# Reload waits for the query, key and value buffers shared by the later batches

A Trainium2 kernel in raw Bass, reviewed for correctness before it was run.

## The reference

~~~python
import numpy as np
import jax
import jax.numpy as jnp
def _softmax(x, axis=-1):
    return jax.nn.softmax(x, axis=axis)
def _gelu(x):
    return jax.nn.gelu(x, approximate=True)
def _silu(x):
    return jax.nn.silu(x)
def _sigmoid(x):
    return jax.nn.sigmoid(x)
def _layernorm(x, axis=-1, eps=1e-05):
    m = jnp.mean(x, axis=axis, keepdims=True)
    v = jnp.var(x, axis=axis, keepdims=True)
    return (x - m) / jnp.sqrt(v + eps)
def _scatter_add(tgt, idx, src, axis=0):
    return tgt.at[idx].add(src)
def _segment_sum(src, seg, n):
    return jax.ops.segment_sum(src, seg, n)
kernel_name = 'mk_xattn_ffn_d1_seqx_r8_5beb38'
def setup_inputs(seed: int=0):
    np.random.seed(seed)
    _w = jnp.asarray
    def _rec_inputs():
        import jax
        import jax.numpy as jnp
        _rk = jax.random.key(seed)
        x = -0.0003929 + 0.9999 * jax.random.normal(jax.random.fold_in(_rk, 1), (4, 256, 512), jnp.float32)
        _lenS = 256 - jax.random.randint(jax.random.fold_in(_rk, 7), (4,), 0, max(1, 256 // 4) + 1, jnp.int32)
        _lenS2 = 64 - jax.random.randint(jax.random.fold_in(_rk, 8), (4,), 0, max(1, 64 // 4) + 1, jnp.int32)
        _ctx_1024P = jax.random.normal(jax.random.fold_in(_rk, 11), (4, 16, 128), jnp.float32)
        _ctx_1024c = jax.random.dirichlet(jax.random.fold_in(_rk, 511), 0.3 * jnp.ones((16,), jnp.float32), (4, 64))
        _ctx_1024t = jnp.einsum('bsk,bkd->bsd', _ctx_1024c, _ctx_1024P)
        _ctx_1024t = _ctx_1024t * jax.lax.rsqrt(jnp.mean(jnp.square(_ctx_1024t)) + 1e-12) * 0.953939
        ctx_1024 = -1.39393e-06 + 0.999914 * (_ctx_1024t + 0.3 * jax.random.normal(jax.random.fold_in(_rk, 611), (4, 64, 128), jnp.float32))
        _validS = jnp.arange(256)[None, :] < _lenS[:, None]
        _validS2 = jnp.arange(64)[None, :] < _lenS2[:, None]
        _causal = jnp.tril(jnp.ones((256, 256), dtype=bool))
        mask_SxS2_ff0 = jnp.where(jnp.ones((256, 64), dtype=bool), 0.0, -1000000000.0).astype(jnp.float32)
        return (x, ctx_1024, mask_SxS2_ff0)
    x, ctx_1024, mask_SxS2_ff0 = _rec_inputs()
    def _L0_xattn_setup():
        import math
        import jax, jax.numpy as jnp
        import numpy as np
        N_HEADS = 32
        N_KV_HEADS = 8
        N_REP = N_HEADS // N_KV_HEADS
        HEAD_DIM = 512 // N_HEADS
        key = jax.random.key(seed)
        kq, kk, kv = jax.random.split(key, 3)
        B, S, T = (2, 256, 256)
        q = jax.random.normal(kq, (B, S, N_HEADS * HEAD_DIM), dtype=jnp.float32)
        k = jax.random.normal(kk, (B, T, N_KV_HEADS * HEAD_DIM), dtype=jnp.float32)
        v = jax.random.normal(kv, (B, T, N_KV_HEADS * HEAD_DIM), dtype=jnp.float32)
        mask = jnp.zeros((S, T), dtype=jnp.float32)
        return {'q': q, 'k': k, 'v': v, 'start_pos': 0, 'mask': mask}
    _L0_xattn_all = _L0_xattn_setup()
    _L0_xattn_in = {k: v for k, v in _L0_xattn_all.items() if k in ()}
    del _L0_xattn_all
    def _L0_ffn_setup():
        import jax, jax.numpy as jnp
        import numpy as np
        BS = 128
        FP8_MAX = 448.0
        def act_quant(x):
            T, K = x.shape
            xb = x.reshape(T, K // BS, BS)
            amax = jnp.max(jnp.abs(xb), axis=-1)
            scale = amax / FP8_MAX + 1e-12
            xq = (xb / scale[:, :, None]).reshape(T, K)
            return (xq, scale)
        def linear_dsv3(x, wq, w_scale):
            T, K = x.shape
            N = wq.shape[0]
            xq, xs = act_quant(x)
            xdq = (xq.reshape(T, K // BS, BS) * xs[:, :, None]).reshape(T, K)
            wdq = (wq.reshape(N // BS, BS, K // BS, BS) * w_scale[:, None, :, None]).reshape(N, K)
            return xdq @ wdq.T
        key = jax.random.key(seed)
        ks = jax.random.split(key, 4)
        DIM, INTER = (512, 1792)
        def make_qweight(k, n, m):
            w = jax.random.normal(k, (n, m), dtype=jnp.float32) * 0.02
            wb = w.reshape(n // BS, BS, m // BS, BS)
            amax = jnp.max(jnp.abs(wb), axis=(1, 3))
            scale = amax / FP8_MAX + 1e-12
            wq = (wb / scale[:, None, :, None]).reshape(n, m)
            return (wq, scale)
        x = jax.random.normal(ks[0], (2, 128, DIM), dtype=jnp.float32)
        w1, w1_scale = make_qweight(ks[1], INTER, DIM)
        w3, w3_scale = make_qweight(ks[2], INTER, DIM)
        w2, w2_scale = make_qweight(ks[3], DIM, INTER)
        return {'x': x, 'w1': w1, 'w1_scale': w1_scale, 'w3': w3, 'w3_scale': w3_scale, 'w2': w2, 'w2_scale': w2_scale}
    _L0_ffn_all = _L0_ffn_setup()
    _L0_ffn_in = {k: v for k, v in _L0_ffn_all.items() if k in ('w1', 'w1_scale', 'w3', 'w3_scale', 'w2', 'w2_scale')}
    del _L0_ffn_all
    return {'x': x, 'ctx_1024': ctx_1024, 'mask_SxS2_ff0': mask_SxS2_ff0, 'L0_ffn_w1': _L0_ffn_in['w1'], 'L0_ffn_w1_scale': _L0_ffn_in['w1_scale'], 'L0_ffn_w3': _L0_ffn_in['w3'], 'L0_ffn_w3_scale': _L0_ffn_in['w3_scale'], 'L0_ffn_w2': _L0_ffn_in['w2'], 'L0_ffn_w2_scale': _L0_ffn_in['w2_scale']}
def reference(x, ctx_1024, mask_SxS2_ff0, L0_ffn_w1, L0_ffn_w1_scale, L0_ffn_w3, L0_ffn_w3_scale, L0_ffn_w2, L0_ffn_w2_scale):
    import jax
    import jax.numpy as jnp
    def _L0_xattn_ref(q, k, v, start_pos, mask):
        import math
        import jax, jax.numpy as jnp
        import numpy as np
        N_HEADS = 32
        N_KV_HEADS = 8
        N_REP = N_HEADS // N_KV_HEADS
        HEAD_DIM = 512 // N_HEADS
        b, s, _ = q.shape
        t = k.shape[1]
        xq = q.reshape(b, s, N_KV_HEADS, N_REP, HEAD_DIM)
        xk = k.reshape(b, t, N_KV_HEADS, HEAD_DIM)
        xv = v.reshape(b, t, N_KV_HEADS, HEAD_DIM)
        scores = jnp.einsum('bsgrd,btgd->bgrst', xq, xk) / math.sqrt(HEAD_DIM)
        scores = scores + mask
        probs = jax.nn.softmax(scores.astype(jnp.float32), axis=-1).astype(q.dtype)
        out = jnp.einsum('bgrst,btgd->bsgrd', probs, xv)
        return out.reshape(b, s, N_HEADS * HEAD_DIM)
    def _L0_ffn_ref(x, w1, w1_scale, w3, w3_scale, w2, w2_scale):
        import jax, jax.numpy as jnp
        import numpy as np
        BS = 128
        FP8_MAX = 448.0
        def act_quant(x):
            T, K = x.shape
            xb = x.reshape(T, K // BS, BS)
            amax = jnp.max(jnp.abs(xb), axis=-1)
            scale = amax / FP8_MAX + 1e-12
            xq = (xb / scale[:, :, None]).reshape(T, K)
            return (xq, scale)
        def linear_dsv3(x, wq, w_scale):
            T, K = x.shape
            N = wq.shape[0]
            xq, xs = act_quant(x)
            xdq = (xq.reshape(T, K // BS, BS) * xs[:, :, None]).reshape(T, K)
            wdq = (wq.reshape(N // BS, BS, K // BS, BS) * w_scale[:, None, :, None]).reshape(N, K)
            return xdq @ wdq.T
        B, S, D = x.shape
        xf = x.reshape(-1, D)
        g = linear_dsv3(xf, w1, w1_scale)
        u = linear_dsv3(xf, w3, w3_scale)
        h = jax.nn.silu(g) * u
        y = linear_dsv3(h, w2, w2_scale)
        return y.reshape(B, S, D)
    x = x + _L0_xattn_ref(_layernorm(x, axis=-1), ctx_1024, ctx_1024, 0, mask_SxS2_ff0)
    x = x + _L0_ffn_ref(_layernorm(x, axis=-1), L0_ffn_w1, L0_ffn_w1_scale, L0_ffn_w3, L0_ffn_w3_scale, L0_ffn_w2, L0_ffn_w2_scale)
    return x
_drawn_inputs = setup_inputs
def setup_inputs(seed=0):
    import zlib
    import numpy as np
    out = dict(_drawn_inputs(seed))
    spreads = {'mask_SxS2_ff0': (0.0, 0.649)}
    factors = {'L0_ffn_w1_scale': 8.0, 'L0_ffn_w3_scale': 8.0, 'L0_ffn_w2_scale': 8.0}
    for name, (base, spread) in spreads.items():
        noise = np.random.default_rng([zlib.crc32(name.encode()), seed]).standard_normal(out[name].shape)
        drawn = base * np.exp(spread * noise) if base else spread * noise
        out[name] = jnp.asarray(drawn.astype(out[name].dtype))
    for name, factor in factors.items():
        out[name] = (out[name] * factor).astype(out[name].dtype)
    return out
~~~

## The kernel before

This version failed with a data race:

~~~text
RaceCondition: Single-core race (core 0)
WRITE(keys0) without proper synchronization with prior op READ(keys0) which is PE instruction #372, but this WRITE is only synchronized with PE instructions through #358. The current op is SDMA packets on HWDGE queue of SP (qSPDynamicHW) engines 0,1,2,3,4,5,6,7,8,9,10,11,12,13,14,15 (#39 on engine 0).
Prior Instruction I-877 :  PE Matmult out=[dt.float32@bank6_set:[[512, 128], [1, 256]]] in=[dt.float32@xc0_set+768:[[1024, 128], [1, 256]], dt.float32@keys0_set+1792:[[2048, 128], [1, 128]]] start_tensor_calc=False stop_tensor_calc=True tile_size=(128, 128) tile_position=(0, 0) 
Current Instruction I-115 :  SP DMACopy wait:S[s_done]>=16 out=[dt.float32@keys0_set:[[2048, 128], [1, 2048]]] in=[dt.float32@kd_dram_set+786432:[[2048, 128], [1, 2048]]] queue=qSPDynamicHW mode=Copy oob_is_err=True cce_op=AluOpType.bypass single_packet=False ant_dge_precooked=True  update:S[in_k0]+=16
~~~

~~~python
from contextlib import ExitStack
import numpy as np
import concourse.bass as bass
from concourse import mybir
F32 = mybir.dt.float32
F32R = mybir.dt.float32r
I32 = mybir.dt.int32
ALU = mybir.AluOpType
ACT = mybir.ActivationFunctionType
AX = mybir.AxisListType
P = 128
B, S, T, D, INTER = 4, 256, 64, 512, 1792
OCTS = D // P
GROUPS = 8
HALVES = T // 32
TB = S // 32
BLOCK = 2 * S
CHUNKS = INTER // P
STEPS = CHUNKS // 2
SLOTS = 3 * STEPS
UNITS = 3 * CHUNKS
RING = 7
STAGE = 3
AHEAD = 3
SEEDS = 3
EPS = 1e-5
RSQRT_MAGIC = float(0x5F3759DF)
class Schedule:
    def __init__(self, front, lead, back, values, octet, mean1, var1, mean2, var2):
        self.front, self.lead, self.back, self.values, self.octet = front, lead, back, values, octet
        self.mean1, self.var1, self.mean2, self.var2 = mean1, var1, mean2, var2
    def group(self, slot, shift):
        return self.front.index(slot - shift) if slot - shift in self.front else None
ALONE = [Schedule([4, 5, 6, 7, 8, 9, 10, 11], 1, 1, 1, 2, 1, 3, 15, 17),
         Schedule([12, 13, 14, 15, 16, 17, 18, 19], 1, 1, 1, 2, 5, 7, 22, 24)]
ALONE_SLOTS = 25
FIRST_UNITS = [13, 14, 15]
BESIDE = Schedule([5, 6, 8, 9, 11, 12, 14, 15], 0, 1, 2, 2, 1, 3, 18, 20)
def build(nc, xq, xr, kd, vd, mask, sel, scales, w1, w3, w2, out):
    with ExitStack() as ctx:
        def sb(name, shape, dt=F32):
            return ctx.enter_context(nc.sbuf_tensor(name, shape, dt))
        def sem(name):
            return ctx.enter_context(nc.semaphore(name))
        x_q = [sb(f"x_q{k}", [P, OCTS, S]) for k in range(2)]
        res = [sb(f"res{k}", [P, OCTS, BLOCK]) for k in range(2)]
        xn_hi = [sb(f"xn_hi{k}", [P, OCTS, BLOCK], F32R) for k in range(2)]
        xn_lo = [sb(f"xn_lo{k}", [P, OCTS, BLOCK], F32R) for k in range(2)]
        keys = [sb(f"keys{k}", [P, GROUPS * HALVES, P]) for k in range(2)]
        values_ = [sb(f"values_{k}", [P, GROUPS * HALVES, P]) for k in range(2)]
        mask_raw = sb("mask_raw", [P, S])
        mask_split = sb("mask_split", [P, S], F32R)
        sel_raw = sb("sel_raw", [P, HALVES + 1, P])
        sel_r = sb("sel_r", [P, HALVES, P], F32R)
        ones = sb("ones", [P, P])
        zeros = sb("zeros", [P, BLOCK], mybir.dt.bfloat16)
        fsum = sb("fsum", [P, 2, S])
        fsum1 = sb("fsum1", [P, S])
        xc = [sb(f"xc{k}", [P, OCTS, S]) for k in range(3)]
        xsq = sb("xsq", [P, OCTS, S])
        var8 = sb("var8", [P, TB])
        shifted = sb("shifted", [P, TB], I32)
        rs8 = sb("rs8", [P, TB])
        newton = sb("newton", [P, TB])
        rstd = sb("rstd", [P, S])
        max16 = sb("max16", [P, HALVES, TB])
        max8 = sb("max8", [P, TB])
        max_rows = sb("max_rows", [P, S])
        max_pair = sb("max_pair", [P, 2, S])
        shifted_s = sb("shifted_s", [P, 2, HALVES, S])
        e = sb("e", [P, 2, HALVES, S])
        sum16 = sb("sum16", [P, 2, HALVES, TB])
        sum8 = sb("sum8", [P, 2, 2, TB])
        inv8 = sb("inv8", [P, 2, TB])
        inv_rows = sb("inv_rows", [P, S])
        att = sb("att", [P, 2, S])
        w_raw = sb("w_raw", [P, STAGE, 4, P])
        w_hi = sb("w_hi", [P, RING, 4, P], F32R)
        w_lo = sb("w_lo", [P, RING, 4, P], F32R)
        scl = sb("scl", [P, CHUNKS + 1, 3, 4])
        th = sb("th", [P, BLOCK])
        tg = sb("tg", [P, BLOCK])
        h = sb("h", [P, 2, BLOCK])
        h_hi = sb("h_hi", [P, 2, BLOCK], F32R)
        h_lo = sb("h_lo", [P, 2, BLOCK], F32R)
        bank = [ctx.enter_context(nc.psum_tensor(f"bank{k}", [P, BLOCK], F32)) for k in range(8)]
        y_ps, g_ps, u_ps = bank[0:4], bank[4], bank[5]
        mean_alone, mean_beside = bank[2][:, 0:S], bank[7][:, S:2 * S]
        s_alone, a_alone = [bank[6], g_ps, bank[0], bank[1]], [bank[7], u_ps]
        s_beside, a_beside = bank[6], bank[7]
        in_const = sem("in_const")
        in_scl = sem("in_scl")
        in_xq = [sem(f"in_xq{k}") for k in range(2)]
        in_xr = [sem(f"in_xr{k}") for k in range(B)]
        in_k = [sem(f"in_k{k}") for k in range(2)]
        in_v = [sem(f"in_v{k}") for k in range(2)]
        in_w = [sem(f"in_w{k}") for k in range(STAGE)]
        out_done = sem("out_done")
        const_set = sem("const_set")
        const_act = sem("const_act")
        mask_done = sem("mask_done")
        scl_done = sem("scl_done")
        dve_link = sem("dve_link")
        ln_sum = sem("ln_sum")
        ln_stat = sem("ln_stat")
        ln_xc = sem("ln_xc")
        ln_sq = sem("ln_sq")
        ln_rstd = sem("ln_rstd")
        ln_xn = sem("ln_xn")
        ln_xn_pool = sem("ln_xn_pool")
        s_done = sem("s_done")
        max_done = sem("max_done")
        s_shifted = sem("s_shifted")
        s_taken = sem("s_taken")
        e_done = sem("e_done")
        e_summed = sem("e_summed")
        pv_done = sem("pv_done")
        a_taken = sem("a_taken")
        res_done = sem("res_done")
        xn_hi_done = sem("xn_hi_done")
        xn_lo_done = sem("xn_lo_done")
        wd_up_done = sem("wd_up_done")
        wd_down_done = sem("wd_down_done")
        w_hi_done = sem("w_hi_done")
        w_lo_done = sem("w_lo_done")
        g_done = sem("g_done")
        u_done = sem("u_done")
        y_step = sem("y_step")
        th_done = sem("th_done")
        tg_done = sem("tg_done")
        h_done = sem("h_done")
        h_hi_done = sem("h_hi_done")
        h_lo_done = sem("h_lo_done")
        y_taken = sem("y_taken")
        GU0, Y0 = 1, 2
        XN0 = 1
        LINKS = 2 * (1 + 1 + 4 + 3 * SEEDS + 1 + 1) + GROUPS * 4 + OCTS * 2
        def norm(b, which):
            return 2 * which + b if isinstance(b, int) and b < 2 else 2 * b + which
        def chunk(blk, i, j):
            return CHUNKS * blk + STEPS * i + j
        def unit_ahead(blk, i, slot):
            u = UNITS * blk + SLOTS * i + slot + AHEAD
            return u, not (isinstance(u, int) and u >= 2 * UNITS)
        block = ctx.enter_context(nc.Block())
        @block.sync
        def _(sp):
            def load_query(b):
                if b >= 2:
                    sp.wait_ge(ln_xc, norm(b - 2 if b == 2 else b - 1, 0) + 1)
                sp.dma_start(x_q[b % 2 if b < 2 else 0][:, :, :], xq[b, :, :, :])\
                  .then_inc(in_xq[b % 2 if b < 2 else 0], 16)
            def load_keys(b):
                if b >= 2:
                    sp.wait_ge(s_done, GROUPS * (b - 1))
                k = b if b < 2 else 0
                sp.dma_start(keys[k][:, :, :], kd[b, :, :, :]).then_inc(in_k[k], 16)
            def load_values(b):
                if b >= 2:
                    sp.wait_ge(pv_done, GROUPS * (b - 1))
                k = b if b < 2 else 0
                sp.dma_start(values_[k][:, :, :], vd[b, :, :, :]).then_inc(in_v[k], 16)
            def load_residual(b):
                sp.dma_start(res[b // 2][:, :, (b % 2) * S:(b % 2 + 1) * S], xr[b, :, :, :])\
                  .then_inc(in_xr[b], 16)
            def load_unit(u):
                n, kind = u % UNITS // 3, u % 3
                if u >= STAGE:
                    sp.wait_ge(w_lo_done, u - STAGE + 1)
                sp.dma_start(w_raw[:, u % STAGE, :, :], [w1, w3, w2][kind][n, :, :, :])\
                  .then_inc(in_w[u % STAGE], 16)
            def store_block(blk):
                for o in range(OCTS):
                    sp.wait_ge(y_taken, OCTS * blk + o + 1)
                    sp.dma_start(out[blk, :, o, :], res[blk][:, o, :]).then_inc(out_done, 16)
            load_query(0)
            sp.dma_start(mask_raw[:, :], mask).then_inc(in_const, 16)
            sp.dma_start(sel_raw[:, :, :], sel).then_inc(in_const, 16)
            load_keys(0)
            load_query(1)
            load_values(0)
            load_residual(0)
            load_keys(1)
            load_values(1)
            load_residual(1)
            sp.dma_start(scl[:, :, :, :], scales).then_inc(in_scl, 16)
            for u in range(AHEAD):
                load_unit(u)
            load_residual(2)
            load_residual(3)
            load_query(2)
            load_keys(2)
            load_values(2)
            for u in range(AHEAD, 2 * UNITS):
                load_unit(u)
                if u == SLOTS:
                    load_query(3)
                    load_keys(3)
                    load_values(3)
                if u == UNITS + 2 * STAGE:
                    store_block(0)
            store_block(1)
            sp.wait_ge(out_done, 16 * 2 * OCTS)
        @block.tensor
        def _(pe):
            def stat_alone(b, which, src):
                if norm(b, which) > 0:
                    pe.wait_ge(ln_rstd, norm(b, which))
                for o in range(OCTS):
                    last = pe.matmul(mean_alone, ones[:, :], src[:, o, :], start=(o == 0), stop=(o == OCTS - 1))
                last.then_inc(ln_stat, 1)
            def stat_beside(count):
                pe.wait_ge(ln_sum, count)
                pe.matmul(mean_beside, ones[:, :], fsum1[:, :], start=True, stop=True).then_inc(ln_stat, 1)
            def score_products(dst, kb, g):
                for half in range(HALVES):
                    d = dst[:, half * S:(half + 1) * S]
                    pe.matmul(d, sel_r[:, half, :], mask_split[:, :], start=True, stop=False)
                    last = pe.matmul(d, keys[kb][:, HALVES * g + half, :], xc[kb][:, g // 2, :], start=False, stop=True)
                last.then_inc(s_done, 1)
            def value_products(dst, kb, g):
                for half in range(HALVES):
                    last = pe.matmul(dst[:, 0:S], values_[kb][:, HALVES * g + half, :], e[:, g % 2, half, :],
                                     start=(g % 2 == 0 and half == 0), stop=(g % 2 == 1 and half == HALVES - 1))
                last.then_inc(pv_done, 1)
            def attention_alone(b, slot):
                plan = ALONE[b]
                if slot == plan.mean1:
                    pe.wait_ge(in_xq[b], 16)
                    stat_alone(b, 0, x_q[b])
                if slot == plan.var1:
                    pe.wait_ge(ln_sq, norm(b, 0) + 1)
                    stat_alone(b, 0, xsq)
                g = plan.group(slot, -plan.lead)
                if g is not None:
                    n = GROUPS * b + g
                    if g == 0:
                        pe.wait_ge(const_act, 2)
                        pe.wait_ge(mask_done, 1)
                        pe.wait_ge(in_k[b], 16)
                        pe.wait_ge(ln_xn, norm(b, 0) + 1)
                        pe.wait_ge(ln_xn_pool, norm(b, 0) + 1)
                    if n >= 4:
                        pe.wait_ge(e_done, n - 3)
                    score_products(s_alone[n % 4], b, g)
                g = plan.group(slot, plan.values)
                if g is not None:
                    o = OCTS * b + g // 2
                    if g == 0:
                        pe.wait_ge(in_v[b], 16)
                    if g % 2 == 0 and o >= 2:
                        pe.wait_ge(a_taken, o - 1)
                    pe.wait_ge(e_done, GROUPS * b + g + 1)
                    value_products(a_alone[o % 2], b, g)
                g = plan.group(slot, 0)
                if g is not None:
                    n = GROUPS * b + g
                    pe.wait_ge(max_done, n + 1)
                    pe.matmul(s_alone[n % 4][:, :].rearrange("p (h s) -> p h s", h=HALVES), sel_raw[:, HALVES, :],
                              max_pair[:, n % 2, :].unsqueeze(1).broadcast_to([P, HALVES, S]),
                              start=False, stop=True, skip_group_check=True).then_inc(s_shifted, 1)
                if slot == plan.mean2:
                    pe.wait_ge(res_done, OCTS * b + OCTS)
                    stat_alone(b, 1, res[0][:, :, S * b:S * b + S])
                if slot == plan.var2:
                    pe.wait_ge(ln_sq, norm(b, 1) + 1)
                    stat_alone(b, 1, xsq)
            def attention_beside(i, slot):
                plan = BESIDE
                if slot == plan.mean1:
                    stat_beside(4 * i + 1)
                if slot == plan.var1:
                    stat_beside(4 * i + 2)
                g = plan.group(slot, -plan.lead)
                if g is not None:
                    if g == 0:
                        pe.wait_ge(in_k[0], 16 * i + 32)
                        pe.wait_ge(ln_xn, norm(2 + i, 0) + 1)
                    pe.wait_ge(e_done, GROUPS * (2 + i) + g)
                    score_products(s_beside, 0, g)
                g = plan.group(slot, plan.values)
                if g is not None:
                    if g == 0:
                        pe.wait_ge(in_v[0], 16 * i + 32)
                    if g % 2 == 0:
                        pe.wait_ge(a_taken, OCTS * (2 + i) + g // 2)
                    pe.wait_ge(e_done, GROUPS * (2 + i) + g + 1)
                    value_products(a_beside, 0, g)
                if slot == plan.mean2:
                    stat_beside(4 * i + 3)
                if slot == plan.var2:
                    stat_beside(4 * i + 4)
            def hidden_half(blk, i, j, kind):
                n, ring = chunk(blk, i, j), (3 * j + kind) % RING
                pe.wait_ge(w_hi_done, 3 * n + kind + 1)
                pe.wait_ge(w_lo_done, 3 * n + kind + 1)
                if j > 0:
                    pe.wait_ge([tg_done, h_done][kind], n)
                dst = [g_ps, u_ps][kind]
                for o in range(OCTS):
                    hi, lo = xn_hi[blk][:, o, :], xn_lo[blk][:, o, :]
                    pe.matmul(dst[:, :], w_hi[:, ring, o, :], hi, start=(o == 0), stop=False)
                    pe.matmul(dst[:, :], w_hi[:, ring, o, :], lo, start=False, stop=False)
                    last = pe.matmul(dst[:, :], w_lo[:, ring, o, :], hi, start=False, stop=(o == OCTS - 1))
                last.then_inc([g_done, u_done][kind], 1)
            def output_step(blk, i, j):
                n, ring = chunk(blk, i, j), (3 * j + 2) % RING
                pe.wait_ge(w_hi_done, 3 * n + 3)
                pe.wait_ge(w_lo_done, 3 * n + 3)
                pe.wait_ge(h_hi_done, n + 1)
                pe.wait_ge(h_lo_done, n + 1)
                hi, lo = h_hi[:, j % 2, :], h_lo[:, j % 2, :]
                for o in range(OCTS):
                    y = y_ps[o][:, :]
                    pe.matmul(y, w_hi[:, ring, o, :], hi, start=False, stop=False, skip_group_check=True)
                    pe.matmul(y, w_hi[:, ring, o, :], lo, start=False, stop=False, skip_group_check=True)
                    last = pe.matmul(y, w_lo[:, ring, o, :], hi, start=False, stop=False, skip_group_check=True)
                last.then_inc(y_step, 1)
            def seed(blk):
                for o in range(OCTS):
                    z = pe.matmul(y_ps[o][:, :], zeros[:, 0:P], zeros[:, :], start=True, stop=True,
                                  skip_group_check=True)
                    if blk == 0:
                        z.then_inc([y_step, y_step, g_done, u_done][o], 1)
            def ffn(blk, i, attend):
                for j in range(STEPS):
                    hidden_half(blk, i, j, 0)
                    if attend:
                        attention_beside(i, 3 * j)
                    hidden_half(blk, i, j, 1)
                    if attend:
                        attention_beside(i, 3 * j + 1)
                    if j > 0:
                        output_step(blk, i, j - 1)
                    if attend:
                        attention_beside(i, 3 * j + 2)
                output_step(blk, i, STEPS - 1)
            pe.wait_ge(const_set, 1)
            for slot in range(ALONE_SLOTS):
                attention_alone(0, slot)
                attention_alone(1, slot)
            pe.wait_ge(xn_hi_done, 2)
            pe.wait_ge(xn_lo_done, 2 + XN0)
            seed(0)
            with pe.Fori(0, 2) as i:
                ffn(0, i, True)
            pe.wait_ge(xn_hi_done, 4)
            pe.wait_ge(xn_lo_done, 4 + XN0)
            pe.wait_ge(y_taken, OCTS)
            seed(1)
            with pe.Fori(0, 2) as i:
                ffn(1, i, False)
        @block.vector
        def _(dve):
            links = [0, 0]
            def step(ins):
                links[1] += 1
                ins.then_inc(dve_link, 1)
                return links[0] + links[1]
            def link(ins):
                dve.wait_ge(dve_link, step(ins))
            def octet_sums(src):
                link(dve.tensor_tensor(fsum[:, :, :], src[:, 0:2, :], src[:, 2:4, :], ALU.add))
                dve.tensor_tensor(fsum1[:, :], fsum[:, 0, :], fsum[:, 1, :], ALU.add).then_inc(ln_sum, 1)
            def centre(b, which, dst, src, mean_ps):
                dve.wait_ge(ln_stat, 2 * norm(b, which) + 1)
                if which == 1:
                    dve.wait_ge(xn_lo_done, b + XN0)
                dve.tensor_tensor(dst[:, :, :], src, mean_ps.unsqueeze(1).broadcast_to([P, OCTS, S]),
                                  ALU.subtract).then_inc(ln_xc, 1)
            def inverse_deviation(b, which, scale, alone):
                mean_ps = mean_alone if alone else mean_beside
                dve.wait_ge(ln_stat, 2 * norm(b, which) + 2)
                link(dve.tensor_reduce(var8[:, :], mean_ps.rearrange("p (a b) -> p a b", b=32), AX.X, ALU.max,
                                       apply_transpose=True))
                link(dve.tensor_scalar(var8[:, :], var8[:, :], EPS, None, ALU.add))
                link(dve.tensor_scalar(shifted[:, :], var8[:, :].bitcast(I32), 1, None, ALU.logical_shift_right))
                link(dve.tensor_scalar(rs8[:, :].bitcast(I32), shifted[:, :], -1.0, RSQRT_MAGIC,
                                       ALU.mult, ALU.add))
                for _ in range(SEEDS):
                    link(dve.scalar_tensor_tensor(out=newton[:, :], in0=rs8[:, :], scalar=-0.5, in1=rs8[:, :],
                                                  op0=ALU.mult, op1=ALU.mult))
                    link(dve.tensor_tensor(newton[:, :], newton[:, :], var8[:, :], ALU.mult))
                    link(dve.scalar_tensor_tensor(out=rs8[:, :], in0=newton[:, :], scalar=1.5, in1=rs8[:, :],
                                                  op0=ALU.add, op1=ALU.mult))
                link(dve.tensor_scalar(rs8[:, :], rs8[:, :], scale, None, ALU.mult))
                if alone and norm(b, which) > 0:
                    dve.wait_ge(ln_xn_pool, norm(b, which))
                rows = dve.transpose(rstd[:, :].rearrange("p (a b) -> p a b", b=32),
                                     rs8[:, :].unsqueeze(2).broadcast_to([P, TB, 32]))
                if alone:
                    rows.then_inc(ln_rstd, 1)
                    dve.wait_ge(ln_rstd, norm(b, which) + 1)
                else:
                    link(rows)
            def normalise(dst, octets):
                dve.tensor_tensor(dst[:, 0:octets, :], dst[:, 0:octets, :],
                                  rstd[:, :].unsqueeze(1).broadcast_to([P, octets, S]), ALU.mult).then_inc(ln_xn, 1)
            def maxima(scores):
                return step(dve.tensor_reduce(max16[:, :, :].rearrange("p h j -> p (h j)"),
                                              scores.rearrange("p (a b) -> p a b", b=32), AX.X, ALU.max,
                                              apply_transpose=True))
            def sums(b, g):
                dve.wait_ge(e_done, GROUPS * b + g + 1)
                return step(dve.tensor_reduce(sum16[:, g % 2, :, :].rearrange("p h j -> p (h j)"),
                                              e[:, g % 2, :, :].rearrange("p h (a b) -> p (h a) b", b=32), AX.X,
                                              ALU.add, apply_transpose=True))
            def add_halves(g):
                dve.tensor_tensor(sum8[:, g // 2 % 2, g % 2, :], sum16[:, g % 2, 0, :], sum16[:, g % 2, 1, :],
                                  ALU.add).then_inc(e_summed, 1)
            def inverse_sums(b, o):
                dve.wait_ge(e_summed, GROUPS * b + 2 * o + 2)
                return step(dve.reciprocal(inv8[:, :, :].rearrange("p g j -> p (g j)"),
                                           sum8[:, o % 2, :, :].rearrange("p g j -> p (g j)")))
            def divide(b, o, count, src):
                dve.wait_ge(dve_link, count)
                link(dve.transpose(inv_rows[:, :].rearrange("p (a g b) -> p a g b", g=2, b=16),
                                   inv8[:, :, :].rearrange("p g j -> p j g").unsqueeze(3)
                                   .broadcast_to([P, TB, 2, 16])))
                dve.wait_ge(pv_done, GROUPS * b + 2 * o + 2)
                dve.tensor_tensor(att[:, o % 2, :], src[:, 0:S], inv_rows[:, :], ALU.mult).then_inc(a_taken, 1)
            def attention_alone(b, slot):
                plan = ALONE[b]
                if slot == plan.mean1:
                    centre(b, 0, xc[b], x_q[b][:, :, :], mean_alone)
                if slot == plan.var1:
                    inverse_deviation(b, 0, 0.25, True)
                    normalise(xc[b], OCTS // 2)
                gf, gb, go = plan.group(slot, 0), plan.group(slot, plan.back), plan.group(slot, plan.octet)
                if gf is not None:
                    n = GROUPS * b + gf
                    dve.wait_ge(s_done, n + 1)
                    reduced = maxima(s_alone[n % 4][:, :])
                if gb is not None:
                    summed = sums(b, gb)
                if gf is not None:
                    dve.wait_ge(dve_link, reduced)
                    if n > 0:
                        dve.wait_ge(max_done, n)
                    reduced = step(dve.tensor_tensor(max8[:, :], max16[:, 0, :], max16[:, 1, :], ALU.max))
                if gb is not None:
                    dve.wait_ge(dve_link, summed)
                    add_halves(gb)
                if gf is not None:
                    dve.wait_ge(dve_link, reduced)
                    if n >= 2:
                        dve.wait_ge(s_shifted, n - 1)
                    dve.transpose(max_pair[:, n % 2, :].rearrange("p (a b) -> p a b", b=32),
                                  max8[:, :].unsqueeze(2).broadcast_to([P, TB, 32])).then_inc(max_done, 1)
                if go is not None and go % 2 == 1:
                    o = go // 2
                    inverted = inverse_sums(b, o)
                    if OCTS * b + o >= 2:
                        dve.wait_ge(res_done, OCTS * b + o - 1)
                    divide(b, o, inverted, a_alone[o % 2])
                if slot == plan.mean2:
                    centre(b, 1, xc[2], res[0][:, :, S * b:S * b + S], mean_alone)
                if slot == plan.var2:
                    inverse_deviation(b, 1, 1.0, True)
                    normalise(xc[2], OCTS // 2)
            def attention_beside(i, slot):
                b, plan = 2 + i, BESIDE
                stream = res[1][:, :, bass.ds(S * i, S)]
                if slot == plan.mean1 - 1:
                    dve.wait_ge(in_xq[0], 16 * i + 32)
                    octet_sums(x_q[0][:, :, :])
                if slot == plan.mean1:
                    centre(b, 0, xc[0], x_q[0][:, :, :], mean_beside)
                if slot == plan.var1 - 1:
                    dve.wait_ge(ln_sq, norm(b, 0) + 1)
                    octet_sums(xsq[:, :, :])
                if slot == plan.var1:
                    inverse_deviation(b, 0, 0.25, False)
                    normalise(xc[0], OCTS)
                g = plan.group(slot, 0)
                if g is not None:
                    dve.wait_ge(s_done, GROUPS * b + g + 1)
                    dve.wait_ge(dve_link, maxima(s_beside[:, :]))
                    link(dve.tensor_tensor(max8[:, :], max16[:, 0, :], max16[:, 1, :], ALU.max))
                    link(dve.transpose(max_rows[:, :].rearrange("p (a b) -> p a b", b=32),
                                       max8[:, :].unsqueeze(2).broadcast_to([P, TB, 32])))
                    dve.tensor_tensor(shifted_s[:, g % 2, :, :], s_beside.rearrange("p (h s) -> p h s", h=HALVES),
                                      max_rows[:, :].unsqueeze(1).broadcast_to([P, HALVES, S]),
                                      ALU.subtract).then_inc(s_taken, 1)
                g = plan.group(slot, plan.back)
                if g is not None:
                    dve.wait_ge(dve_link, sums(b, g))
                    add_halves(g)
                g = plan.group(slot, plan.octet)
                if g is not None and g % 2 == 1:
                    o = g // 2
                    divide(b, o, inverse_sums(b, o), a_beside)
                    dve.wait_ge(a_taken, OCTS * b + o + 1)
                    dve.tensor_tensor(res[1][:, o, bass.ds(S * i, S)], res[1][:, o, bass.ds(S * i, S)],
                                      att[:, o % 2, :], ALU.add).then_inc(res_done, 1)
                if slot == plan.mean2 - 1:
                    dve.wait_ge(res_done, OCTS * b + OCTS)
                    octet_sums(stream)
                if slot == plan.mean2:
                    centre(b, 1, xc[2], stream, mean_beside)
                if slot == plan.var2 - 1:
                    dve.wait_ge(ln_sq, norm(b, 1) + 1)
                    octet_sums(xsq[:, :, :])
                if slot == plan.var2:
                    inverse_deviation(b, 1, 1.0, False)
                    normalise(xc[2], OCTS)
            def dequantise(blk, i, slot):
                u, there = unit_ahead(blk, i, slot)
                if not there or slot % 3 == 2:
                    return
                n, kind = (STEPS * i + (slot + AHEAD) // 3), slot % 3
                if isinstance(n, int):
                    n = n % CHUNKS if n > CHUNKS else n
                w = w_raw[:, slot % STAGE, :, :]
                dve.wait_ge(in_w[slot % STAGE], 16 * (UNITS // STAGE * blk + SLOTS // STAGE * i
                                                      + (slot + AHEAD) // STAGE + 1))
                dve.tensor_tensor(w, w, scl[:, bass.ds(n, 1), kind, :].rearrange("p a o -> p (a o)")
                                  .unsqueeze(2).broadcast_to([P, 4, P]), ALU.mult).then_inc(wd_up_done, 1)
            def gate(n):
                dve.wait_ge(th_done, n + 1)
                dve.scalar_tensor_tensor(out=tg[:, :], in0=th[:, :], scalar=1.0, in1=g_ps[:, :],
                                         op0=ALU.add, op1=ALU.mult).then_inc(tg_done, 1)
            def hidden(n, j):
                dve.wait_ge(u_done, n + 1 + GU0)
                dve.wait_ge(tg_done, n + 1)
                dve.tensor_tensor(h[:, j % 2, :], tg[:, :], u_ps[:, :], ALU.mult).then_inc(h_done, 1)
            def ffn(blk, i, attend):
                for j in range(STEPS):
                    n = chunk(blk, i, j)
                    for third in range(3):
                        slot = 3 * j + third
                        if third == 1:
                            gate(n)
                        if third == 2:
                            hidden(n, j)
                        dequantise(blk, i, slot)
                        if attend:
                            attention_beside(i, slot)
            def output(blk):
                dve.wait_ge(y_step, CHUNKS * (blk + 1) + Y0)
                for o in range(OCTS):
                    dve.tensor_tensor(res[blk][:, o, :], y_ps[o][:, :], res[blk][:, o, :],
                                      ALU.add).then_inc(y_taken, 1)
            for slot in range(ALONE_SLOTS):
                attention_alone(0, slot)
                attention_alone(1, slot)
                if slot == ALONE[0].mean1 + 1:
                    dve.wait_ge(const_act, 2)
                    dve.tensor_tensor(mask_split[T:P, :], mask_raw[T:P, :], mask_split[T:P, :],
                                      ALU.subtract).then_inc(mask_done, 1)
                if slot in FIRST_UNITS:
                    if slot == FIRST_UNITS[0]:
                        dve.wait_ge(in_scl, 16)
                    dequantise(0, -1, SLOTS - AHEAD + FIRST_UNITS.index(slot))
            links[:] = [links[1], 0]
            links_alone = links[0]
            dve.wait_ge(in_xr[2], 16)
            dve.wait_ge(in_xr[3], 16)
            with dve.Fori(0, 2) as i:
                links[0] = LINKS * i + links_alone
                ffn(0, i, True)
            assert links[1] == LINKS
            output(0)
            for i in range(2):
                ffn(1, i, False)
            output(1)
        @block.scalar
        def _(act):
            def attention(b, slot, plan, shifted_scores, ready, count):
                if slot == plan.mean1:
                    act.wait_ge(ln_xc, norm(b, 0) + 1)
                    act.activation(xsq[:, :, :], xc[b if isinstance(b, int) else 0][:, :, :],
                                   ACT.Square).then_inc(ln_sq, 1)
                g = plan.group(slot, 0)
                if g is not None:
                    n = GROUPS * b + g
                    act.wait_ge(ready, count + g + 1)
                    if not isinstance(n, int) or n >= 2:
                        act.wait_ge(pv_done, n - 1)
                        act.wait_ge(e_summed, n - 1)
                    act.activation(e[:, g % 2, :, :], shifted_scores(g), ACT.Exp).then_inc(e_done, 1)
                if slot == plan.mean2:
                    act.wait_ge(ln_xc, norm(b, 1) + 1)
                    act.activation(xsq[:, :, :], xc[2][:, :, :], ACT.Square).then_inc(ln_sq, 1)
            def attention_alone(b, slot):
                attention(b, slot, ALONE[b],
                          lambda g: s_alone[(GROUPS * b + g) % 4].rearrange("p (h s) -> p h s", h=HALVES),
                          s_shifted, GROUPS * b)
                if slot == ALONE[b].var2:
                    act.wait_ge(ln_xn, norm(b, 1) + 1)
                    act.wait_ge(ln_xn_pool, norm(b, 1) + 1)
                    act.activation(xn_hi[0][:, :, S * b:S * b + S], xc[2][:, :, :], ACT.Copy).then_inc(xn_hi_done, 1)
            def attention_beside(i, slot):
                attention(2 + i, slot, BESIDE, lambda g: shifted_s[:, g % 2, :, :], s_taken, GROUPS * i)
                if slot == BESIDE.var2:
                    act.wait_ge(ln_xn, norm(2 + i, 1) + 1)
                    act.activation(xn_hi[1][:, :, bass.ds(S * i, S)], xc[2][:, :, :], ACT.Copy).then_inc(xn_hi_done, 1)
            def split_unit(blk, i, slot):
                u, there = unit_ahead(blk, i, slot)
                if not there:
                    return
                n, kind = chunk(blk, i, 0) + (slot + AHEAD - RING) // 3, (slot + AHEAD - RING) % 3
                if not isinstance(i, int) or blk > 0:
                    act.wait_ge([g_done, u_done, y_step][kind], n + 1 + [GU0, GU0, Y0][kind])
                m = chunk(blk, i, 0) + (slot + AHEAD) // 3
                if slot % 3 == 2:
                    act.wait_ge(wd_down_done, m + 1)
                else:
                    act.wait_ge(wd_up_done, 2 * m + slot % 3 + 1)
                act.activation(w_hi[:, (slot + AHEAD) % RING, :, :], w_raw[:, slot % STAGE, :, :],
                               ACT.Copy).then_inc(w_hi_done, 1)
            def ffn(blk, i, attend):
                for j in range(STEPS):
                    n = chunk(blk, i, j)
                    for third in range(3):
                        slot = 3 * j + third
                        if third == 1:
                            act.wait_ge(g_done, n + 1 + GU0)
                            act.activation(th[:, :], g_ps[:, :], ACT.Tanh, scale=0.5).then_inc(th_done, 1)
                        if third == 2:
                            act.wait_ge(h_done, n + 1)
                            act.activation(h_hi[:, j % 2, :], h[:, j % 2, :], ACT.Copy).then_inc(h_hi_done, 1)
                        split_unit(blk, i, slot)
                        if attend:
                            attention_beside(i, slot)
            act.wait_ge(in_const, 32)
            act.activation(sel_r[:, :, :], sel_raw[:, 0:HALVES, :], ACT.Copy).then_inc(const_act, 1)
            act.activation(mask_split[:, :], mask_raw[:, :], ACT.Copy).then_inc(const_act, 1)
            for slot in range(ALONE_SLOTS):
                attention_alone(0, slot)
                attention_alone(1, slot)
                if slot in FIRST_UNITS:
                    split_unit(0, -1, SLOTS - AHEAD + FIRST_UNITS.index(slot))
            with act.Fori(0, 2) as i:
                ffn(0, i, True)
            for i in range(2):
                ffn(1, i, False)
        @block.gpsimd
        def _(pool):
            def low(dst, whole, high):
                return pool.tensor_tensor(dst, whole, high.bitcast(F32), ALU.subtract)
            def normalise(b, which, dst):
                pool.wait_ge(ln_rstd, norm(b, which) + 1)
                half = slice(OCTS // 2, OCTS)
                pool.tensor_tensor(dst[:, half, :], dst[:, half, :],
                                   rstd[:, :].unsqueeze(1).broadcast_to([P, OCTS // 2, S]),
                                   ALU.mult).then_inc(ln_xn_pool, 1)
            def attention_alone(b, slot):
                plan = ALONE[b]
                if slot == plan.var1:
                    normalise(b, 0, xc[b])
                g = plan.group(slot, plan.octet)
                if g is not None and g % 2 == 1:
                    o = g // 2
                    if o == 0:
                        pool.wait_ge(in_xr[b], 16)
                    pool.wait_ge(a_taken, OCTS * b + o + 1)
                    stream = res[0][:, o, S * b:S * b + S]
                    pool.tensor_tensor(stream, stream, att[:, o % 2, :], ALU.add).then_inc(res_done, 1)
                if slot == plan.var2:
                    normalise(b, 1, xc[2])
                    low_input(b, 0, S * b)
            def attention_beside(i, slot):
                if slot == BESIDE.var2:
                    low_input(2 + i, 1, S * i)
            def low_input(b, k, off):
                pool.wait_ge(xn_hi_done, b + 1)
                low(xn_lo[k][:, :, bass.ds(off, S)], xc[2][:, :, :],
                    xn_hi[k][:, :, bass.ds(off, S)]).then_inc(xn_lo_done, 1)
            def dequantise(blk, i, slot):
                u, there = unit_ahead(blk, i, slot)
                if not there or slot % 3 != 2:
                    return
                n = STEPS * i + (slot + AHEAD) // 3
                if isinstance(n, int):
                    n = n % CHUNKS if n > CHUNKS else n
                w = w_raw[:, slot % STAGE, :, :]
                pool.wait_ge(in_w[slot % STAGE], 16 * (UNITS // STAGE * blk + SLOTS // STAGE * i
                                                       + (slot + AHEAD) // STAGE + 1))
                pool.tensor_tensor(w, w, scl[:, bass.ds(n, 1), 2, :].rearrange("p a o -> p (a o)")
                                   .unsqueeze(2).broadcast_to([P, 4, P]), ALU.mult).then_inc(wd_down_done, 1)
            def split_unit(blk, i, slot):
                u, there = unit_ahead(blk, i, slot)
                if not there:
                    return
                pool.wait_ge(w_hi_done, u + 1)
                low(w_lo[:, (slot + AHEAD) % RING, :, :], w_raw[:, slot % STAGE, :, :],
                    w_hi[:, (slot + AHEAD) % RING, :, :]).then_inc(w_lo_done, 1)
            def ffn(blk, i, attend):
                for j in range(STEPS):
                    n = chunk(blk, i, j)
                    for third in range(3):
                        slot = 3 * j + third
                        if third == 2:
                            pool.wait_ge(h_hi_done, n + 1)
                            low(h_lo[:, j % 2, :], h[:, j % 2, :], h_hi[:, j % 2, :]).then_inc(h_lo_done, 1)
                        dequantise(blk, i, slot)
                        split_unit(blk, i, slot)
                        if attend:
                            attention_beside(i, slot)
            pool.memset(ones[:, :], 1.0 / D).then_inc(const_set, 1)
            pool.memset(zeros[:, :], 0.0).then_inc(xn_lo_done, XN0)
            for slot in range(ALONE_SLOTS):
                attention_alone(0, slot)
                attention_alone(1, slot)
                if slot == FIRST_UNITS[0] - 1:
                    pool.wait_ge(in_scl, 16)
                    pool.tensor_scalar(scl[:, :, 2, :], scl[:, :, 2, :], 0.5, None, ALU.mult).then_inc(scl_done, 1)
                    pool.wait_ge(scl_done, 1)
                if slot in FIRST_UNITS:
                    dequantise(0, -1, SLOTS - AHEAD + FIRST_UNITS.index(slot))
                    split_unit(0, -1, SLOTS - AHEAD + FIRST_UNITS.index(slot))
            with pool.Fori(0, 2) as i:
                ffn(0, i, True)
            for i in range(2):
                ffn(1, i, False)
def kernel(x, ctx_1024, mask_SxS2_ff0, L0_ffn_w1, L0_ffn_w1_scale, L0_ffn_w3, L0_ffn_w3_scale,
           L0_ffn_w2, L0_ffn_w2_scale):
    import concourse.bacc as bacc
    from concourse.bass_utils import run_bass_kernel_spmd
    x6 = np.asarray(x).reshape(B, S, OCTS, 2, 4, 16)
    c = np.asarray(ctx_1024).reshape(B, HALVES, 32, GROUPS, 16)
    kd = np.zeros((B, 2, 4, 16, GROUPS // 2, 2, HALVES, 4, 32), np.float32)
    vd = np.zeros((B, 4, 32, GROUPS // 2, 2, HALVES, 4, 2, 16), np.float32)
    ck = c.transpose(0, 4, 3, 1, 2).reshape(B, 16, GROUPS // 2, 2, HALVES, 32)
    cv = c.transpose(0, 2, 3, 1, 4).reshape(B, 32, GROUPS // 2, 2, HALVES, 16)
    for r in range(4):
        for two in range(2):
            kd[:, two, r, :, :, two, :, r, :] = ck[:, :, :, two]
            vd[:, r, :, :, two, :, r, two, :] = cv[:, :, :, two]
    mask_t = np.asarray(mask_SxS2_ff0).T
    sel = np.zeros((2, T, HALVES + 1, 4, 32), np.float32)
    for t in range(T):
        sel[:, t, t // 32, :, t % 32] = 1.0
    for row in range(P):
        sel[row // T, row % T, HALVES, row // 32, row % 32] = -1.0
    def up_weights(w):
        w = np.asarray(w).reshape(CHUNKS, P, OCTS, 2, 4, 16)
        return w.transpose(0, 4, 3, 5, 2, 1).reshape(CHUNKS, P, OCTS, P)
    w2 = np.asarray(L0_ffn_w2).reshape(OCTS, 2, 4, 16, CHUNKS, P).transpose(4, 5, 0, 2, 1, 3)
    scales = np.stack([np.asarray(L0_ffn_w1_scale), np.asarray(L0_ffn_w3_scale),
                       np.asarray(L0_ffn_w2_scale).T], axis=1)
    scales = np.concatenate([scales, scales[:1]], axis=0)
    arrays = {
        "xq": x6.transpose(0, 3, 4, 5, 2, 1).reshape(B, P, OCTS, S),
        "xr": x6.transpose(0, 4, 3, 5, 2, 1).reshape(B, P, OCTS, S),
        "kd": kd.reshape(B, P, GROUPS * HALVES, P),
        "vd": vd.reshape(B, P, GROUPS * HALVES, P),
        "mask": np.concatenate([mask_t, mask_t], axis=0),
        "sel": sel.reshape(P, HALVES + 1, P),
        "scales": np.broadcast_to(scales, (P,) + scales.shape),
        "w1": up_weights(L0_ffn_w1),
        "w3": up_weights(L0_ffn_w3),
        "w2": w2.reshape(CHUNKS, P, OCTS, P),
    }
    arrays = {name: np.ascontiguousarray(a) for name, a in arrays.items()}
    nc = bacc.Bacc("TRN2", target_bir_lowering=False, num_devices=1)
    args = {name: nc.dram_tensor(f"{name}_dram", a.shape, F32, kind="ExternalInput").ap()
            for name, a in arrays.items()}
    args["out"] = nc.dram_tensor("out_dram", (2, P, OCTS, BLOCK), F32, kind="ExternalOutput").ap()
    build(nc, **args)
    r = run_bass_kernel_spmd(nc, [{f"{name}_dram": a for name, a in arrays.items()}], core_ids=[0])
    got = r.results[0]["out_dram"].reshape(2, 4, 2, 16, OCTS, 2, S)
    return np.ascontiguousarray(got.transpose(0, 5, 6, 4, 2, 1, 3).reshape(B, S, D))
~~~

## The change

Batches 0 and 1 have their own query, key and value buffers, while batches 2 and 3 both run through buffer 0 so that a register loop can address it. The change names this rule once in `buffer(b)` and names the previous occupant in `last_user(b)`. Each reload then waits until that occupant's last read has been counted: `ln_xc` for queries, `s_done` for keys and `pv_done` for values.

~~~diff
--- before.py
+++ after.py
@@ -144,23 +144,25 @@
             return u, not (isinstance(u, int) and u >= 2 * UNITS)
         block = ctx.enter_context(nc.Block())
         @block.sync
         def _(sp):
+            def buffer(b):
+                return b if b < 2 else 0
+            def last_user(b):
+                return 0 if b == 2 else 2
             def load_query(b):
                 if b >= 2:
-                    sp.wait_ge(ln_xc, norm(b - 2 if b == 2 else b - 1, 0) + 1)
-                sp.dma_start(x_q[b % 2 if b < 2 else 0][:, :, :], xq[b, :, :, :])\
-                  .then_inc(in_xq[b % 2 if b < 2 else 0], 16)
+                    sp.wait_ge(ln_xc, norm(last_user(b), 0) + 1)
+                sp.dma_start(x_q[buffer(b)][:, :, :], xq[b, :, :, :])\
+                  .then_inc(in_xq[buffer(b)], 16)
             def load_keys(b):
                 if b >= 2:
-                    sp.wait_ge(s_done, GROUPS * (b - 1))
-                k = b if b < 2 else 0
-                sp.dma_start(keys[k][:, :, :], kd[b, :, :, :]).then_inc(in_k[k], 16)
+                    sp.wait_ge(s_done, GROUPS * (last_user(b) + 1))
+                sp.dma_start(keys[buffer(b)][:, :, :], kd[b, :, :, :]).then_inc(in_k[buffer(b)], 16)
             def load_values(b):
                 if b >= 2:
-                    sp.wait_ge(pv_done, GROUPS * (b - 1))
-                k = b if b < 2 else 0
-                sp.dma_start(values_[k][:, :, :], vd[b, :, :, :]).then_inc(in_v[k], 16)
+                    sp.wait_ge(pv_done, GROUPS * (last_user(b) + 1))
+                sp.dma_start(values_[buffer(b)][:, :, :], vd[b, :, :, :]).then_inc(in_v[buffer(b)], 16)
             def load_residual(b):
                 sp.dma_start(res[b // 2][:, :, (b % 2) * S:(b % 2 + 1) * S], xr[b, :, :, :])\
                   .then_inc(in_xr[b], 16)
             def load_unit(u):
~~~

## The check

The check is the build for the chip, then a run in the instruction-level simulator with its race detector on. The run must end, and the outputs must be finite and agree with the reference within bounds. The ways it can end:

A. it passes
B. a data race: two accesses to the same memory (SBUF, PSUM or DRAM) that nothing orders, a PSUM bank conflict among them
C. a semaphore race: a wait that different increments can meet, or an increment or clear that is not ordered with a wait and can change what the wait sees
D. deadlock or hang: instructions wait on each other for ever, whether the build finds the cycle, the simulator stops, or the run times out
E. NaN or inf turns up in an output or on the way
F. wrong values: finite, but they differ from the reference by more than the check allows
G. a read of memory that was never written or still holds another tile's data, or an access out of bounds
H. the build refuses the kernel: no space, an operand or instruction that the hardware rules do not allow, or a check of the builder such as low-precision accumulation
I. the chip stops the program with an error

## The review, before the run

**Reload waits.** Buffer 0 holds batch 0, then 2, then 3.
- Keys now wait for `GROUPS * (last_user(b) + 1)`, which is 8 for batch 2 and 24 for batch 3. The old value for batch 3 was 16, which only covered batch 1.
- `s_done` follows PE order. Batch 0 scores in slots 3–10, batch 1 in slots 11–18, and batch 2 in the first loop trip. So 24 is exactly the last read of `keys0` by batch 2.
- `pv_done` has the same shape and the same values.
- The query wait is unchanged: `ln_xc` 1 and 5. Batch 2's `octet_sums` read precedes its `centre` through `ln_sum` and `ln_stat`.

**DMA semaphores.** `in_xq[0]`, `in_k[0]` and `in_v[0]` reach 16, 32 and 48. Consumers wait for `16 * i + 32`. Each later load is issued only after the earlier count has been consumed, so no wait can be met by the wrong load.

**Deadlock from the later waits.** SP now stops after unit 21 until `pv_done` is 24.
- That count comes from PE slot 17 of trip 0.
- PE slot 17 needs `e_done` 24 (ACT slot 15), `a_taken` 11 (DVE slot 14), weights through unit 16 and h of chunk 4.
- Unit 22 is first wanted by DVE in slot 19, and PE slot 17 does not depend on it.
- Unit 21 is loaded before the stop and waits for `w_lo_done` 19, which is Pool slot 15. There is no cycle.

**Loop seam.** `h[:, j % 2]` uses index 0 for chunk 6 and again for chunk 7, and `hidden_half` has no wait for `tg_done` or `h_done` at `j == 0`. The closing `output_step(blk, i, STEPS - 1)` waits for `h_hi_done` and `h_lo_done`. This orders the readers of `h`, `g_ps` and `u_ps` before the next trip. The same holds from block 0 to block 1.

**Trip 1 counts.**
- `LINKS` is 2·17 + 32 + 8 = 74, which matches the traced links.
- `ln_stat` is 13 and 14 for norm 6, `ln_xn` is 7, and `res_done` is 16.
- `xc[2]` is guarded by `xn_lo_done >= b + XN0`.
- `xc[0]` is overwritten only after `ln_stat` 13, which follows batch 2's scores on PE.

**Weights.** Units 42–44 are prepared in trip 1 with scale index 14, the appended copy of chunk 0. Both 21 and 42 are multiples of 7 and of 3, so ring and stage indices agree on all engines. `w_lo` is written only after `w_hi_done`, which follows PE's release of the ring slot.

**PSUM bank 7.** Mean columns and attention columns share the bank, but the stats fall in slots 1, 3, 18 and 20 and the value pairs in slots 7–17. `octet_sums(stream)` follows the last divide, so PE does not write while DVE reads.

**Output.** `seed(1)` waits for `y_taken` 4, `store_block` waits per octet, and the final wait is 128 for eight stores.

**Numerics and layout.** The q, k, v, mask, w1, w2 and w3 transposes and the final transpose are consistent. The half in silu is folded into the w2 scale on all 15 entries.

**Least trusted place.** In `attention_alone`, `score_products` gives each 256-column half its own `start=True` in one bank. PE then adds minus the maximum over all 512 columns with `start=False`. The Trainium skill's PSUM page says a starting matmul clears the written-bits of the whole 2 KiB bank in the quadrants written. By that rule the start of half 1 clears half 0's bits, and the shift overwrites half 0 with minus the maximum. Batches 0 and 1 would then be finite and wrong.

No line closes this. The change does not touch it, and the earlier run stopped on its race before any comparison. The only evidence for it is indirect: leftover expressions such as `b % 2 if b < 2` suggest that this phase came from an earlier kernel with alternating buffers, which may have been checked.

Chances: A 0.57, B 0.05, C 0.01, D 0.03, E 0.01, F 0.30, G 0.01, H 0.01, I 0.01.

Forecast: A

## The result

The version gave wrong values.

~~~text
output 0 (4, 256, 512): relative error 1.062e-01 (under 2e-2 is asked for); farthest at (1, 195, 242): -89.47126007080078 for -21.07281494140625
~~~

## The repair

A later version passed the same check. Against the failing version:

~~~diff
--- before.py
+++ after.py
@@ -217,8 +217,10 @@
             def score_products(dst, kb, g):
                 for half in range(HALVES):
                     d = dst[:, half * S:(half + 1) * S]
-                    pe.matmul(d, sel_r[:, half, :], mask_split[:, :], start=True, stop=False)
-                    last = pe.matmul(d, keys[kb][:, HALVES * g + half, :], xc[kb][:, g // 2, :], start=False, stop=True)
+                    pe.matmul(d, sel_r[:, half, :], mask_split[:, :], start=(half == 0), stop=False,
+                              skip_group_check=True)
+                    last = pe.matmul(d, keys[kb][:, HALVES * g + half, :], xc[kb][:, g // 2, :], start=False,
+                                     stop=(half == HALVES - 1), skip_group_check=True)
                 last.then_inc(s_done, 1)
             def value_products(dst, kb, g):
                 for half in range(HALVES):
~~~

## Why

**The fault.** It lies in lines that the change does not touch. `score_products` fills one bank of 512 fp32 columns in two halves of 256, and each half opens with its own start:

`pe.matmul(d, sel_r[:, half, :], mask_split[:, :], start=True, stop=False)`

For batches 0 and 1 the maximum over the keys is then taken off on the tensor engine. One matmul does this over all 512 columns of the same bank, `s_alone[n % 4][:, :]`, with operand `sel_raw[:, HALVES, :]` (minus the identity) and `start=False, stop=True, skip_group_check=True`.

The Trainium skill's PSUM page says that a starting matmul clears the written-bits of the whole 2 KiB bank in the quadrants it writes, and leaves the data outside its own output alone. A matmul without a start adds where the bit is set and overwrites where it is clear.

The order of events for one group is as follows.
- Half 0, mask matmul with start: the bank's bits are cleared, then set for columns 0–255. The key matmul adds to them.
- Half 1, mask matmul with start: all the bits are cleared again, then set for columns 256–511 only. The key matmul adds there. The data in columns 0–255 is still right.
- The vector engine reads the bank in `maxima` and finds the correct maximum m.
- The shift matmul finds set bits in columns 256–511 and gives score − m. In columns 0–255 it finds clear bits and stores −m.

The exponential of half 0 is therefore exp(−m) for every key. It is as if the score and the mask of the first 32 context positions were zero. The weights stay finite and the normalising sum is built from them, so the run ends with finite wrong values.

Batches 2 and 3 do not take this path. The vector engine subtracts the maximum into `shifted_s`, and no later matmul adds to those scores, so the second start does them no harm. The farthest element, at batch 1, fits this. How 1.062e-01 is spread over the batches is not shown.

**The repair.** `start=(half == 0)` is the cure. The first start clears the bank once. The first matmul of half 1 then finds clear bits in columns 256–511 and overwrites. Both halves keep their bits set, so the shift adds −m to all 512 columns. The arithmetic itself is corrected.

`stop=(half == HALVES - 1)` follows the new grouping. By the same page the stop flag has no observable effect on hardware. `skip_group_check=True` relaxes a check and supplies no values. It goes with half 1 now opening without a start. Whether the kernel would pass the check without it is not run.

**The reviewed change.** The reload waits in `load_keys` and `load_values` have nothing to do with the wrong values. The race on `keys0` was no longer reported, and the run reached the comparison.

## On a chip

Yes, it would do harm on a chip. The Trainium skill's PSUM page describes this as measured on trn2: a second start in the same bank and quadrant makes the first group's next matmul without a start overwrite its partial sum, and no error is raised. Batches 0 and 1 would come out silently wrong there; no chip run is shown.

## The review in hindsight

The review named the cause exactly under "Least trusted place", down to half 0 being overwritten with minus the maximum and batches 0 and 1 being "finite and wrong". It still chose A and gave F only 0.30.

The step that went wrong is the discount: leftover expressions such as `b % 2 if b < 2` "suggest that this phase came from an earlier kernel with alternating buffers, which may have been checked." That is a guess about where the code came from, and nothing confirmed it. The same paragraph said that "No line closes this" and that the earlier run stopped before any comparison, so no shown run had ever compared the values these lines compute.

The code settled the matter before any run. Two halves of `S` = 256 fp32 columns fill one 2 KiB bank, both halves use `start=True`, and the shift spans both with `start=False`. In contrast, `value_products` starts once per pair of groups with `start=(g % 2 == 0 and half == 0)`. A derivation from a stated rule with no line against it should have decided the letter.

The tracing of the reload waits, which led the review to expect neither a race nor a hang, agrees with the run.

## What to carry to other kernels

When several matmul groups share a PSUM bank and a later matmul accumulates over all of them, follow the written-bits for each bank and quadrant. Check that the groups use disjoint columns and that no matmul after the first in that bank and quadrant carries a start before the later add, because a second start there makes that add overwrite the earlier columns.

When a change removes a race that ended the previous run early, that run has tested none of the kernel's values. Unchanged lines need the same tracing as the changed ones.
